# A change to a kernel

A Trainium2 kernel in Tile for eight cores. Each change is traced through the code before it is run; then its result is given, and at the end why.

## The inputs

From the reference program:

~~~python
kernel_name = 'mk_prb_d1_jaxref_r4_4ffff2'
~~~

The reference program's inputs, by name, type and shape, before any split over the cores:

~~~text
L0_attn_x: bfloat16 [16, 512, 256]
L0_attn_log_lambda: bfloat16 [64]
L0_attn_B_w: bfloat16 [64, 256]
L0_attn_C_w: bfloat16 [256, 64]
L0_attn_D_skip: bfloat16 [256]
L0_attn_ssm_norm_w: bfloat16 [256]
L0_attn_ffn_norm_w: bfloat16 [256]
L0_attn_w1: bfloat16 [688, 256]
L0_attn_w2: bfloat16 [256, 688]
L0_attn_w3: bfloat16 [688, 256]
L0_ffn_gate_w: bfloat16 [32, 256]
L0_ffn_gate_bias: bfloat16 [32]
L0_ffn_w_gate: bfloat16 [32, 128, 256]
L0_ffn_w_up: bfloat16 [32, 128, 256]
L0_ffn_w_down: bfloat16 [32, 256, 128]
L0_ffn_sh_gate: bfloat16 [256, 256]
L0_ffn_sh_up: bfloat16 [256, 256]
L0_ffn_sh_down: bfloat16 [256, 256]
~~~

## The kernel

This version passes the check below.

~~~python
import contextlib
import concourse.bass as bass
from concourse import mybir
from concourse.masks import make_identity
BF = mybir.dt.bfloat16
F32 = mybir.dt.float32
ALU = mybir.AluOpType
ACT = mybir.ActivationFunctionType
AX = mybir.AxisListType
P = 128
D = 256
NE = 32
FF = 688
NJ = 8
BLOCKS = [(0, 4), (4, 3), (7, 1)]
CORES = ("core_a", "core_b", "hbm")
GROUP = [list(range(8))]
def input_shard_spec():
    return {"L0_attn_x": (CORES, None, None)}
def kernel(tc, ins, outs):
    nc = tc.nc
    v, s, g, pe, sp = nc.vector, nc.scalar, nc.gpsimd, nc.tensor, nc.sync
    i = {k.replace("L0_", ""): a[tuple([slice(None)] * len(a.shape))] for k, a in ins.items()}
    out = outs[0][:, :, :].flatten_outer_dims()
    x = i["attn_x"].flatten_outer_dims()
    with contextlib.ExitStack() as st:
        const = st.enter_context(tc.sbuf_pool(name="const", bufs=1))
        wp = st.enter_context(tc.sbuf_pool(name="weights", bufs=1))
        act = st.enter_context(tc.sbuf_pool(name="act", bufs=1))
        tmp = st.enter_context(tc.sbuf_pool(name="tmp", bufs=3))
        work = st.enter_context(tc.sbuf_pool(name="work", bufs=4))
        apool = st.enter_context(tc.sbuf_pool(name="apool", bufs=12))
        cbp = st.enter_context(tc.sbuf_pool(name="cbp", bufs=9))
        dram = st.enter_context(tc.tile_pool(name="dram", bufs=1, space=bass.MemoryType.DRAM))
        pacc = st.enter_context(tc.psum_pool(name="pacc", bufs=1))
        pgu = st.enter_context(tc.psum_pool(name="pgu", bufs=4))
        psm = st.enter_context(tc.psum_pool(name="psm", bufs=2))
        x_sb = act.tile([P, NJ, D], BF, name="x_sb")
        xv = x.rearrange("(j p) d -> p j d", p=P)
        s.dma_start(out=x_sb[:, 0:2, :], in_=xv[:, 0:2, :])
        s.dma_start(out=x_sb[:, 2:4, :], in_=xv[:, 2:4, :])
        shg = wp.tile([P, 2, 256], BF, name="shg")
        shu = wp.tile([P, 2, 256], BF, name="shu")
        shd = wp.tile([P, 2, 256], BF, name="shd")
        gT = wp.tile([P, 2, NE], BF, name="gT")
        xT = act.tile([P, 2, 1024], BF, name="xT")
        BwT = wp.tile([P, 2, 64], BF, name="BwT")
        sp.dma_start_transpose(out=xT[:, :, 0:512], in_=x[0:512, :])
        sp.dma_start_transpose(out=gT[:], in_=i["ffn_gate_w"])
        sp.dma_start_transpose(out=shg[:], in_=i["ffn_sh_gate"])
        sp.dma_start_transpose(out=shu[:], in_=i["ffn_sh_up"])
        s.dma_start(out=x_sb[:, 4:8, :], in_=xv[:, 4:8, :])
        ident = const.tile([P, P], BF, name="ident")
        make_identity(nc, ident[:])
        ones = const.tile([P, 512], BF, name="ones")
        v.memset(ones[:], 1.0)
        mhalf = const.tile([P, 4], F32, name="mhalf")
        v.memset(mhalf[:], -0.5)
        warm = const.tile([P, 1], F32, name="warm")
        s.activation(out=warm[:], in_=ones[:, 0:1], func=ACT.Silu)
        lam = const.tile([64, 1], BF, name="lam")
        bias = const.tile([P, NE], BF, name="bias")
        s.dma_start(out=bias[:], in_=i["ffn_gate_bias"].rearrange("(o e) -> o e", o=1).to_broadcast([P, NE]))
        ssw = const.tile([P, 2], BF, name="ssw")
        ffw = const.tile([P, 2], BF, name="ffw")
        dsk = const.tile([P, D], BF, name="dsk")
        ssb = const.tile([P, D], BF, name="ssb")
        Cw = wp.tile([P, 2, 64], BF, name="Cw")
        w2r = wp.tile([P, 2, 48], BF, name="w2r")
        s.dma_start(out=lam[:], in_=i["attn_log_lambda"].rearrange("(n o) -> n o", o=1))
        s.dma_start(out=ssw[:], in_=i["attn_ssm_norm_w"].rearrange("(c p) -> p c", p=P))
        g.dma_start(out=dsk[:], in_=i["attn_D_skip"].rearrange("(o e) -> o e", o=1).to_broadcast([P, D]))
        g.dma_start(out=ssb[:], in_=i["attn_ssm_norm_w"].rearrange("(o e) -> o e", o=1).to_broadcast([P, D]))
        g.dma_start(out=Cw[:], in_=i["attn_C_w"].rearrange("(c p) n -> p c n", p=P))
        g.dma_start(out=ffw[:], in_=i["attn_ffn_norm_w"].rearrange("(c p) -> p c", p=P))
        g.dma_start(out=w2r[:], in_=i["attn_w2"].rearrange("(c p) f -> p c f", p=P)[:, :, 640:688])
        FP = 6 * P
        w1T = wp.tile([P, 2, FP], BF, name="w1T")
        w3T = wp.tile([P, 2, FP], BF, name="w3T")
        w2T = wp.tile([P, 6, D], BF, name="w2T")
        wgv = i["ffn_w_gate"].rearrange("e i h -> (e i) h")
        wuv = i["ffn_w_up"].rearrange("e i h -> (e i) h")
        wdv = i["ffn_w_down"].rearrange("e h i -> (e h) i")
        NW = 8
        EW = NE // NW
        wg, wu, wd = [], [], []
        for k in range(NW):
            a = wp.tile([P, 2, EW * P], BF, name=f"wg{k}")
            sp.dma_start_transpose(out=a[:], in_=wgv[k * EW * P:(k + 1) * EW * P, :])
            b = wp.tile([P, 2, EW * P], BF, name=f"wu{k}")
            sp.dma_start_transpose(out=b[:], in_=wuv[k * EW * P:(k + 1) * EW * P, :])
            if k == 0:
                sp.dma_start_transpose(out=shd[:], in_=i["ffn_sh_down"])
            c = wp.tile([P, 1, EW * D], BF, name=f"wd{k}")
            sp.dma_start_transpose(out=c[:], in_=wdv[k * EW * D:(k + 1) * EW * D, :])
            wg.append(a)
            wu.append(b)
            wd.append(c)
            if k == 1:
                sp.dma_start_transpose(out=xT[:, :, 512:1024], in_=x[512:1024, :])
                sp.dma_start_transpose(out=BwT[:], in_=i["attn_B_w"])
        sp.dma_start_transpose(out=w1T[:, :, 0:FF], in_=i["attn_w1"])
        sp.dma_start_transpose(out=w3T[:, :, 0:FF], in_=i["attn_w3"])
        sp.dma_start_transpose(out=w2T[:, 0:5, :], in_=i["attn_w2"][:, 0:640])
        wps = psm.tile([P, 512], F32, name="wps", tag="sm")
        for k in range(8):
            pe.matmul(wps[:], lhsT=ones[:, 0:P], rhs=ones[:], start=True, stop=True)
        mv = const.tile([P, NJ, 2], F32, name="mv")
        rstd = const.tile([P, NJ], F32, name="rstd")
        ve = const.tile([P, NJ], F32, name="ve")
        xn = act.tile([P, NJ, D], BF, name="xn")
        xnT = act.tile([P, 2, 1024], BF, name="xnT")
        def ln(j0, n):
            for j in range(j0, j0 + n):
                bs = tmp.tile([P, 6], F32, name="bs")
                v.bn_stats(out=bs[:], in_=x_sb[:, j, :])
                v.bn_aggr(out=mv[:, j, :], in_=bs[:])
            js = slice(j0, j0 + n)
            v.tensor_scalar_add(ve[:, js], mv[:, js, 1], 1e-5)
            g.tensor_tensor(out=rstd[:, js], in0=ve[:, js], in1=mhalf[:, 0:n], op=ALU.pow)
            for j in range(j0, j0 + n):
                v.tensor_scalar(out=xn[:, j, :], in0=x_sb[:, j, :], scalar1=mv[:, j, 0:1], scalar2=rstd[:, j:j + 1],
                                op0=ALU.subtract, op1=ALU.mult)
        def transposed(dst, src, j0, n, scale=None):
            pt = psm.tile([P, 2, n, P], BF, name="pt", tag="sm")
            for k in range(n):
                for c in range(2):
                    pe.transpose(pt[:, c, k, :], src[:, j0 + k, c * P:(c + 1) * P], ident[:])
            for c in range(2):
                d = dst[:, c, j0 * P:(j0 + n) * P]
                sv = pt[:, c, :, :].rearrange("p a b -> p (a b)")
                if scale is not None:
                    s.activation(out=d, in_=sv, func=ACT.Copy, scale=scale[:, c:c + 1])
                elif c == 0 or j0 >= 4:
                    s.copy(out=d, in_=sv)
                else:
                    v.tensor_copy(d, sv)
        ln(0, 2)
        ln(2, 2)
        wsum = const.tile([P, NE], F32, name="wsum")
        bias5 = const.tile([P, NE], F32, name="bias5")
        v.tensor_scalar_add(bias5[:], bias[:], 0.5)
        cd = [dram.tile([NE, 512], BF, name=f"cd{h}") for h in range(2)]
        BIG = 1e30
        sh3 = [P, 4, NE]
        def b3(a, n):
            return a.unsqueeze(2).to_broadcast([P, 4, n])
        def e3(a):
            return a.unsqueeze(1).to_broadcast(sh3)
        def route_steps(h):
            js = slice(4 * h, 4 * h + 4)
            R = {}
            def t(name, shape, dt=F32):
                R[name] = act.tile(shape, dt, name=f"{name}{h}", tag=f"r_{name}")
                return R[name]
            def s0():
                if h == 0:
                    ws = psm.tile([P, NE], F32, name="ws", tag="sm")
                    for c in range(2):
                        pe.matmul(ws[:], lhsT=ones[:, 0:P], rhs=gT[:, c, :], start=(c == 0), stop=(c == 1))
                    v.tensor_copy(wsum[:], ws[:])
                lg = psm.tile(sh3, F32, name="lg", tag="sm")
                for k in range(4):
                    j = 4 * h + k
                    for c in range(2):
                        pe.matmul(lg[:, k, :], lhsT=xT[:, c, j * P:(j + 1) * P], rhs=gT[:, c, :], start=(c == 0), stop=(c == 1))
                R["lg"] = lg
            def s1():
                lg = R["lg"]
                mw = t("mw", sh3)
                g.tensor_tensor(out=mw[:], in0=e3(wsum[:]), in1=b3(mv[:, js, 0], NE), op=ALU.mult)
                v.tensor_tensor(out=mw[:], in0=lg[:], in1=mw[:], op=ALU.subtract)
                v.tensor_tensor(out=mw[:], in0=mw[:], in1=b3(rstd[:, js], NE), op=ALU.mult)
                th = t("th", sh3)
                s.activation(out=th[:], in_=mw[:], func=ACT.Tanh, scale=0.5)
                scores = t("scores", sh3)
                g.tensor_scalar(out=scores[:], in0=th[:], scalar1=0.5, scalar2=0.5, op0=ALU.mult, op1=ALU.add)
                sc = t("sc", sh3)
                v.scalar_tensor_tensor(out=sc[:], in0=th[:], scalar=0.5, in1=e3(bias5[:]), op0=ALU.mult, op1=ALU.add)
            def s2():
                scp = R["sc"][:].rearrange("p j (g a b) -> p (j g) a b", a=2, b=2)
                hi = t("hi", [P, 32, 2])
                pr = t("pr", [P, 32, 2])
                v.tensor_tensor(out=hi[:], in0=scp[:, :, :, 0], in1=scp[:, :, :, 1], op=ALU.max)
                v.tensor_tensor(out=pr[:], in0=scp[:, :, :, 0], in1=scp[:, :, :, 1], op=ALU.add)
                gs = t("gs", [P, 32])
                g2 = t("g2", [P, 32])
                v.tensor_tensor(out=gs[:], in0=hi[:, :, 0], in1=hi[:, :, 1], op=ALU.add)
                v.tensor_tensor(out=g2[:], in0=pr[:, :, 0], in1=pr[:, :, 1], op=ALU.max)
                v.tensor_tensor(out=gs[:], in0=gs[:], in1=g2[:], op=ALU.max)
                gm = t("gm", [P, 32])
                gtop = t("gtop", [P, 4, 8])
                for k in range(4):
                    v.max(out=gtop[:, k, :], in_=gs[:, k * 8:(k + 1) * 8])
                v.memset(gtop[:, :, 4:8], -BIG)
                for k in range(4):
                    v.match_replace(out=gm[:, k * 8:(k + 1) * 8], in_to_replace=gtop[:, k, :], in_values=gs[:, k * 8:(k + 1) * 8],
                                    imm_value=BIG)
            def s3():
                msk = t("msk", sh3)
                v.scalar_tensor_tensor(out=msk[:].rearrange("p j (g a) -> p (j g) a", a=4),
                                       in0=R["gm"][:].unsqueeze(2).to_broadcast([P, 32, 4]), scalar=BIG,
                                       in1=R["sc"][:].rearrange("p j (g a) -> p (j g) a", a=4), op0=ALU.is_equal, op1=ALU.mult)
                top = t("top", [P, 4, 8])
                mr = t("mr", sh3)
                for k in range(4):
                    v.max(out=top[:, k, :], in_=msk[:, k, :])
                for k in range(4):
                    v.match_replace(out=mr[:, k, :], in_to_replace=top[:, k, :], in_values=msk[:, k, :], imm_value=BIG)
            def s4():
                cw = t("cw", sh3)
                v.scalar_tensor_tensor(out=cw[:], in0=R["mr"][:], scalar=BIG, in1=R["scores"][:], op0=ALU.is_equal, op1=ALU.mult)
                den = t("den", [P, 4])
                v.reduce_sum(out=den[:], in_=cw[:], axis=AX.X)
                v.tensor_scalar_add(den[:], den[:], 1e-20)
                v.reciprocal(den[:], den[:])
                comb = t("comb", sh3, BF)
                v.scalar_tensor_tensor(out=comb[:], in0=cw[:], scalar=2.5, in1=b3(den[:], NE), op0=ALU.mult, op1=ALU.mult)
                cps = psm.tile([NE, 512], BF, name="cps", tag="sm")
                for k in range(4):
                    pe.transpose(cps[:, k * P:(k + 1) * P], comb[:, k, :], ident[:])
                cT = t("cT", [NE, 512], BF)
                s.copy(out=cT[:], in_=cps[:])
                if h == 0:
                    for e4 in range(2):
                        tt = cbp.tile([P, 4, 512], BF, name="cb", tag="cb")
                        cbs[0, e4] = tt[:]
                        for k in range(4):
                            src = cT[e4 * 4 + k:e4 * 4 + k + 1, :]
                            g.dma_start(out=tt[:, k, :], in_=src.unsqueeze(1).to_broadcast([1, P, 512]))
                        if e4 == 0:
                            g.dma_start(out=cd[h][:], in_=cT[:])
                else:
                    g.dma_start(out=cd[h][:], in_=cT[:])
            return [s0, s1, s2, s3, s4]
        def load_cb(b, e4, eng):
            j0, nj = BLOCKS[b]
            T = nj * P
            t = cbp.tile([P, 2048], BF, name="cb", tag="cb")
            tv = t[:, 0:4 * T].rearrange("p (e t) -> p e t", e=4)
            h, jj = divmod(j0, 4)
            src = cd[h][e4 * 4:(e4 + 1) * 4, jj * P:jj * P + T]
            ins_ = eng.dma_start(out=tv, in_=src.unsqueeze(0).to_broadcast([P, 4, T]))
            return tv, ins_
        CwT = wp.tile([64, D], BF, name="CwT")
        dsw = const.tile([P, D], BF, name="dsw")
        lamf = const.tile([64, 1], F32, name="lamf")
        ffwf = const.tile([P, 2], F32, name="ffwf")
        v2 = const.tile([P, NJ], F32, name="v2")
        r2 = const.tile([P, NJ], F32, name="r2")
        ms = const.tile([P, NJ], F32, name="ms")
        r3 = const.tile([P, NJ], F32, name="r3")
        x2 = act.tile([P, NJ, D], F32, name="x2")
        xd = act.tile([P, 4, D], F32, name="xd")
        z = act.tile([P, NJ, D], BF, name="z")
        zT = act.tile([P, 2, 1024], BF, name="zT")
        hsT = {}
        def ssm_setup():
            s.activation(out=lamf[:], in_=lam[:], func=ACT.Tanh, scale=0.5)
            v.tensor_scalar(out=lamf[:], in0=lamf[:], scalar1=0.5, scalar2=0.5, op0=ALU.mult, op1=ALU.add)
            for c in range(2):
                v.tensor_scalar_mul(BwT[:, c, :], BwT[:, c, :], ssw[:, c:c + 1])
            g.tensor_tensor(out=dsw[:], in0=dsk[:], in1=ssb[:], op=ALU.mult)
            v.tensor_copy(ffwf[:], ffw[:])
            ctp = psm.tile([64, D], BF, name="ctp", tag="sm")
            for c in range(2):
                pe.transpose(ctp[:, c * P:(c + 1) * P], Cw[:, c, :], ident[:])
            s.copy(out=CwT[:], in_=ctp[:])
        def w2_tail():
            g.memset(w1T[:, :, FF:FP], 0.0)
            g.memset(w3T[:, :, FF:FP], 0.0)
            g.memset(w2T[:, 5, :], 0.0)
            w2p = psm.tile([48, D], BF, name="w2p", tag="sm")
            for c in range(2):
                pe.transpose(w2p[:, c * P:(c + 1) * P], w2r[:, c, :], ident[:])
            s.copy(out=w2T[0:48, 5, :], in_=w2p[:])
        def r2_step(h):
            js = slice(4 * h, 4 * h + 4)
            g.tensor_tensor(out=v2[:, js], in0=rstd[:, js], in1=rstd[:, js], op=ALU.mult)
            g.tensor_tensor(out=v2[:, js], in0=v2[:, js], in1=mv[:, js, 1], op=ALU.mult)
            g.tensor_scalar(out=v2[:, js], in0=v2[:, js], scalar1=1e-6, scalar2=None, op0=ALU.add)
            g.tensor_tensor(out=r2[:, js], in0=v2[:, js], in1=mhalf[:], op=ALU.pow)
        def xd_step(h):
            for k in range(4):
                j = 4 * h + k
                g.tensor_tensor(out=xd[:, j % 4, :], in0=xn[:, j, :], in1=dsw[:], op=ALU.mult)
                g.tensor_scalar(out=xd[:, j % 4, :], in0=xd[:, j % 4, :], scalar1=r2[:, j:j + 1], scalar2=None, op0=ALU.mult)
                g.tensor_tensor(out=xd[:, j % 4, :], in0=xd[:, j % 4, :], in1=xn[:, j, :], op=ALU.add)
        def scan_step(h):
            js = slice(4 * h, 4 * h + 4)
            bu = psm.tile([P, 4, 64], F32, name="bu", tag="sm")
            for k in range(4):
                j = 4 * h + k
                for c in range(2):
                    pe.matmul(bu[:, k, :], lhsT=xnT[:, c, j * P:(j + 1) * P], rhs=BwT[:, c, :], start=(c == 0), stop=(c == 1))
            bus = act.tile([P, 4, 64], BF, name=f"bus{h}")
            v.tensor_tensor(out=bus[:], in0=bu[:], in1=r2[:, js].unsqueeze(2).to_broadcast([P, 4, 64]), op=ALU.mult)
            bt = psm.tile([64, 512], BF, name="bt", tag="sm")
            for k in range(4):
                pe.transpose(bt[:, k * P:(k + 1) * P], bus[:, k, :], ident[:])
            hsT[h] = act.tile([64, 512], BF, name=f"hsT{h}")
            v.tensor_tensor_scan(out=hsT[h][:], data0=lamf[:].to_broadcast([64, 512]), data1=bt[:], initial=0.0,
                                 op0=ALU.mult, op1=ALU.add)
        def x2_step(j):
            h, k = divmod(j, 4)
            yp = psm.tile([P, D], F32, name="yp", tag="sm")
            pe.matmul(yp[:], lhsT=hsT[h][:, k * P:(k + 1) * P], rhs=CwT[:], start=True, stop=True)
            v.tensor_tensor(out=x2[:, j, :], in0=xd[:, j % 4, :], in1=yp[:], op=ALU.add)
            sq = tmp.tile([P, D], F32, name="sq")
            s.activation(out=sq[:], in_=x2[:, j, :], func=ACT.Square, accum_out=ms[:, j:j + 1])
        def z_step(h):
            js = slice(4 * h, 4 * h + 4)
            g.tensor_scalar(out=ms[:, js], in0=ms[:, js], scalar1=1.0 / D, scalar2=1e-6, op0=ALU.mult, op1=ALU.add)
            g.tensor_tensor(out=r3[:, js], in0=ms[:, js], in1=mhalf[:], op=ALU.pow)
            for k in range(4):
                j = 4 * h + k
                s.activation(out=z[:, j, :], in_=x2[:, j, :], func=ACT.Copy, scale=r3[:, j:j + 1])
        def base_step(h):
            for k in range(4):
                j = 4 * h + k
                g.tensor_tensor(out=x2[:, j, :], in0=x2[:, j, :], in1=x_sb[:, j, :], op=ALU.add)
        units = []
        for k in range(2):
            units.append(dict(wg=lambda c, k=k: shg[:, c, k * P:(k + 1) * P], wu=lambda c, k=k: shu[:, c, k * P:(k + 1) * P],
                              wd=shd[:, k, :], src=xnT, c=None))
        for e in range(NE):
            q, r = divmod(e, EW)
            units.append(dict(wg=lambda c, q=q, r=r: wg[q][:, c, r * P:(r + 1) * P], wu=lambda c, q=q, r=r: wu[q][:, c, r * P:(r + 1) * P],
                              wd=wd[q][:, 0, r * D:(r + 1) * D], src=xnT, c=e))
        for f in range(6):
            units.append(dict(wg=lambda c, f=f: w1T[:, c, f * P:(f + 1) * P], wu=lambda c, f=f: w3T[:, c, f * P:(f + 1) * P],
                              wd=w2T[:, f, :], src=zT, c=None))
        order = {1: units[0:2] + units[2:34] + units[34:40],
                 4: units[2:34] + units[0:2] + units[34:36] + units[36:40]}
        r0 = route_steps(0)
        r1 = route_steps(1)
        cbs = {}
        last_pool = []
        def cb_load(b, es, eng):
            for e4 in es:
                cbs[b, e4], ii = load_cb(b, e4, eng)
                last_pool.append(ii)
        bg = {
            (0, 2): [r0[4], lambda: cb_load(0, range(2, 8), g)],
            (0, 9): [lambda: ln(4, 2)],
            (0, 10): [lambda: ln(6, 2)],
            (0, 11): [ssm_setup, lambda: r2_step(0)],
            (0, 12): [lambda: xd_step(0)],
            (0, 13): [lambda: transposed(xnT, xn, 4, 4)],
            (0, 14): [lambda: scan_step(0)],
            (0, 16): [lambda: x2_step(0)],
            (0, 17): [lambda: x2_step(1)],
            (0, 18): [lambda: x2_step(2)],
            (0, 19): [lambda: x2_step(3)],
            (0, 21): [lambda: z_step(0), w2_tail],
            (0, 23): [lambda: transposed(zT, z, 0, 4, ffwf), lambda: base_step(0)],
            (0, 25): [r1[0], r1[1]],
            (0, 27): [r1[2]],
            (0, 29): [r1[3]],
            (0, 31): [r1[4], lambda: cb_load(1, range(0, 8), g)],
            (0, 33): [lambda: r2_step(1), lambda: xd_step(1)],
            (1, 2): [lambda: scan_step(1)],
            (1, 4): [lambda: x2_step(4)],
            (1, 5): [lambda: x2_step(5)],
            (1, 6): [lambda: x2_step(6)],
            (1, 7): [lambda: x2_step(7)],
            (1, 9): [lambda: z_step(1)],
            (1, 11): [lambda: transposed(zT, z, 4, 4, ffwf), lambda: base_step(1)],
            (1, 20): [lambda: cb_load(2, range(0, 8), g)],
        }
        r0[0]()
        transposed(xnT, xn, 0, 2)
        transposed(xnT, xn, 2, 2)
        r0[1]()
        r0[2]()
        r0[3]()
        last = {}
        every = [act.tile([P, 8, n, D], BF, name=f"every{b}") for b, (j0, n) in enumerate(BLOCKS)]
        mine = [act.tile([P, n, D], BF, name=f"mine{b}") for b, (j0, n) in enumerate(BLOCKS)]
        def block(b):
            j0, nj = BLOCKS[b]
            T = nj * P
            t0 = j0 * P
            G = 512 // T
            if b == 2:
                acc = [psm.tile([P, 2, D], F32, name="acc2", tag="sm")]
            else:
                acc = [pacc.tile([P, 2, D], F32, name=f"acc{b}_{k}", tag=f"acc{k}") for k in range(2)]
            us = order[G]
            nb = len(us) // G
            for ub in range(nb):
                grp = us[ub * G:(ub + 1) * G]
                with contextlib.ExitStack() as es:
                    if (b, ub) != (0, 2):
                        for ii in last.values():
                            es.enter_context(tc.issue_after(ii.ins))
                    for f in bg.get((b, ub), []):
                        f()
                gp = pgu.tile([P, G, T], F32, name="gp", tag="gu")
                up = pgu.tile([P, G, T], F32, name="up", tag="gu")
                for dst, key in ((gp, "wg"), (up, "wu")):
                    for k, u in enumerate(grp):
                        for c in range(2):
                            pe.matmul(dst[:, k, :], lhsT=u[key](c), rhs=u["src"][:, c, t0:t0 + T], start=(c == 0), stop=(c == 1))
                sg = work.tile([P, G, T], BF, name="sg", tag="sg")
                last["act"] = s.activation(out=sg[:], in_=gp[:], func=ACT.Silu)
                a = apool.tile([P, G, T], BF, name="a", tag="a")
                last["dve"] = v.tensor_tensor(out=a[:], in0=sg[:], in1=up[:], op=ALU.mult)
                if grp[0]["c"] is not None:
                    e = grp[0]["c"]
                    a2 = work.tile([P, G, T], BF, name="a2", tag="a2")
                    v.tensor_tensor(out=a2[:], in0=a[:], in1=cbs[b, e // 4][:, e % 4:e % 4 + G, :], op=ALU.mult)
                    a = a2
                for k, u in enumerate(grp):
                    ui = ub * G + k
                    for jj in range(nj):
                        pe.matmul(acc[jj // 2][:, jj % 2, :], lhsT=a[:, k, jj * P:(jj + 1) * P], rhs=u["wd"],
                                  start=(ui == 0 and jj % 2 == 0), stop=(ui == len(us) - 1), skip_group_check=True)
            for jj in range(nj):
                v.tensor_tensor(out=mine[b][:, jj, :], in0=acc[jj // 2][:, jj % 2, :], in1=x2[:, j0 + jj, :], op=ALU.add)
        ov = out.rearrange("(r j p) d -> p r j d", r=8, p=P)
        def store(cc, b, engs):
            j0, nj = BLOCKS[b]
            cc.wait_inc(cc.sems[b], 16, acquire=[every[b][:]])
            n = 8 // len(engs)
            for k, eng in enumerate(engs):
                for r in range(k * n, (k + 1) * n):
                    eng.dma_start(out=ov[:, r, j0:j0 + nj, :], in_=every[b][:, r, :, :])
        block(0)
        tc.hold_ready_signals(GROUP, last_pool[-1].ins)
        with tc.collective(replica_groups=GROUP, shared_outs=[t[:] for t in every], sems=len(BLOCKS)) as cc:
            for b in range(len(BLOCKS)):
                if b:
                    block(b)
                cc.remote_dma_broadcast_einops(every[b][:], mine[b][:], remote_sem=cc.sems[b], repeat="R p j f -> S p R j f")
            store(cc, 0, [sp])
            store(cc, 1, [sp])
            store(cc, 2, [sp, s])
~~~

## The check

Each version is built for the chip and then run in the instruction-level simulator with its race detector on. The run must end, and the outputs must be finite and agree with the reference within bounds. A version can fail by a data race, a semaphore race, a deadlock, NaN or inf, wrong values, a read of memory that it has not written, or a refusal by the build. The simulator fills memory that was never written with NaN and refuses most reads of bytes that still belong to an earlier tile. Tile gives a tile its slot at its first write; tiles of one tag take their slots in the order in which the code first writes them, while other ready work may be reordered; a deadlock over slots is found when the kernel is built.

## Change 1, to the kernel above

~~~diff
--- before.py
+++ after.py
@@ -37,7 +37,9 @@
         psm = st.enter_context(tc.psum_pool(name="psm", bufs=2))
         x_sb = act.tile([P, NJ, D], BF, name="x_sb")
         xv = x.rearrange("(j p) d -> p j d", p=P)
-        s.dma_start(out=x_sb[:, 0:2, :], in_=xv[:, 0:2, :])
+        order_pool = contextlib.ExitStack()
+        order_pool.enter_context(tc.manual_schedule(engines={mybir.EngineType.Pool}))
+        sp.dma_start(out=x_sb[:, 0:2, :], in_=xv[:, 0:2, :])
         s.dma_start(out=x_sb[:, 2:4, :], in_=xv[:, 2:4, :])
         shg = wp.tile([P, 2, 256], BF, name="shg")
         shu = wp.tile([P, 2, 256], BF, name="shu")
@@ -50,10 +52,10 @@
         sp.dma_start_transpose(out=shg[:], in_=i["ffn_sh_gate"])
         sp.dma_start_transpose(out=shu[:], in_=i["ffn_sh_up"])
         s.dma_start(out=x_sb[:, 4:8, :], in_=xv[:, 4:8, :])
+        ones = const.tile([P, 512], BF, name="ones")
+        v.memset(ones[:], 1.0)
         ident = const.tile([P, P], BF, name="ident")
         make_identity(nc, ident[:])
-        ones = const.tile([P, 512], BF, name="ones")
-        v.memset(ones[:], 1.0)
         mhalf = const.tile([P, 4], F32, name="mhalf")
         v.memset(mhalf[:], -0.5)
         warm = const.tile([P, 1], F32, name="warm")
@@ -102,9 +104,15 @@
         sp.dma_start_transpose(out=w1T[:, :, 0:FF], in_=i["attn_w1"])
         sp.dma_start_transpose(out=w3T[:, :, 0:FF], in_=i["attn_w3"])
         sp.dma_start_transpose(out=w2T[:, 0:5, :], in_=i["attn_w2"][:, 0:640])
-        wps = psm.tile([P, 512], F32, name="wps", tag="sm")
-        for k in range(8):
-            pe.matmul(wps[:], lhsT=ones[:, 0:P], rhs=ones[:], start=True, stop=True)
+        wps = pgu.tile([P, 512], F32, name="wps", tag="gu")
+        def warm_up(n, after=None):
+            with contextlib.ExitStack() as es:
+                if after is not None:
+                    es.enter_context(tc.issue_after(after.ins))
+                for k in range(n):
+                    ii = pe.matmul(wps[:], lhsT=ones[:, 0:P], rhs=ones[:], start=True, stop=True)
+            return ii
+        warm_up(8)
         mv = const.tile([P, NJ, 2], F32, name="mv")
         rstd = const.tile([P, NJ], F32, name="rstd")
         ve = const.tile([P, NJ], F32, name="ve")
@@ -125,7 +133,7 @@
             pt = psm.tile([P, 2, n, P], BF, name="pt", tag="sm")
             for k in range(n):
                 for c in range(2):
-                    pe.transpose(pt[:, c, k, :], src[:, j0 + k, c * P:(c + 1) * P], ident[:])
+                    ii = pe.transpose(pt[:, c, k, :], src[:, j0 + k, c * P:(c + 1) * P], ident[:])
             for c in range(2):
                 d = dst[:, c, j0 * P:(j0 + n) * P]
                 sv = pt[:, c, :, :].rearrange("p a b -> p (a b)")
@@ -135,6 +143,7 @@
                     s.copy(out=d, in_=sv)
                 else:
                     v.tensor_copy(d, sv)
+            return ii
         ln(0, 2)
         ln(2, 2)
         wsum = const.tile([P, NE], F32, name="wsum")
@@ -163,7 +172,7 @@
                 for k in range(4):
                     j = 4 * h + k
                     for c in range(2):
-                        pe.matmul(lg[:, k, :], lhsT=xT[:, c, j * P:(j + 1) * P], rhs=gT[:, c, :], start=(c == 0), stop=(c == 1))
+                        R["mm"] = pe.matmul(lg[:, k, :], lhsT=xT[:, c, j * P:(j + 1) * P], rhs=gT[:, c, :], start=(c == 0), stop=(c == 1))
                 R["lg"] = lg
             def s1():
                 lg = R["lg"]
@@ -232,7 +241,7 @@
                             g.dma_start(out=cd[h][:], in_=cT[:])
                 else:
                     g.dma_start(out=cd[h][:], in_=cT[:])
-            return [s0, s1, s2, s3, s4]
+            return [s0, s1, s2, s3, s4, R]
         def load_cb(b, e4, eng):
             j0, nj = BLOCKS[b]
             T = nj * P
@@ -280,8 +289,8 @@
             g.tensor_tensor(out=v2[:, js], in0=v2[:, js], in1=mv[:, js, 1], op=ALU.mult)
             g.tensor_scalar(out=v2[:, js], in0=v2[:, js], scalar1=1e-6, scalar2=None, op0=ALU.add)
             g.tensor_tensor(out=r2[:, js], in0=v2[:, js], in1=mhalf[:], op=ALU.pow)
-        def xd_step(h):
-            for k in range(4):
+        def xd_step(h, ks=range(4)):
+            for k in ks:
                 j = 4 * h + k
                 g.tensor_tensor(out=xd[:, j % 4, :], in0=xn[:, j, :], in1=dsw[:], op=ALU.mult)
                 g.tensor_scalar(out=xd[:, j % 4, :], in0=xd[:, j % 4, :], scalar1=r2[:, j:j + 1], scalar2=None, op0=ALU.mult)
@@ -308,11 +317,12 @@
             v.tensor_tensor(out=x2[:, j, :], in0=xd[:, j % 4, :], in1=yp[:], op=ALU.add)
             sq = tmp.tile([P, D], F32, name="sq")
             s.activation(out=sq[:], in_=x2[:, j, :], func=ACT.Square, accum_out=ms[:, j:j + 1])
-        def z_step(h):
+        def r3_step(h):
             js = slice(4 * h, 4 * h + 4)
             g.tensor_scalar(out=ms[:, js], in0=ms[:, js], scalar1=1.0 / D, scalar2=1e-6, op0=ALU.mult, op1=ALU.add)
             g.tensor_tensor(out=r3[:, js], in0=ms[:, js], in1=mhalf[:], op=ALU.pow)
-            for k in range(4):
+        def z_step(h, ks):
+            for k in ks:
                 j = 4 * h + k
                 s.activation(out=z[:, j, :], in_=x2[:, j, :], func=ACT.Copy, scale=r3[:, j:j + 1])
         def base_step(h):
@@ -342,35 +352,42 @@
                 last_pool.append(ii)
         bg = {
             (0, 2): [r0[4], lambda: cb_load(0, range(2, 8), g)],
-            (0, 9): [lambda: ln(4, 2)],
-            (0, 10): [lambda: ln(6, 2)],
-            (0, 11): [ssm_setup, lambda: r2_step(0)],
-            (0, 12): [lambda: xd_step(0)],
+            (0, 4): [lambda: r2_step(0), lambda: xd_step(0, [0])],
+            (0, 9): [ssm_setup, lambda: ln(4, 2), lambda: xd_step(0, [1])],
+            (0, 10): [lambda: ln(6, 2), lambda: xd_step(0, [2, 3])],
+            (0, 12): [lambda: scan_step(0)],
             (0, 13): [lambda: transposed(xnT, xn, 4, 4)],
-            (0, 14): [lambda: scan_step(0)],
-            (0, 16): [lambda: x2_step(0)],
-            (0, 17): [lambda: x2_step(1)],
-            (0, 18): [lambda: x2_step(2)],
-            (0, 19): [lambda: x2_step(3)],
-            (0, 21): [lambda: z_step(0), w2_tail],
-            (0, 23): [lambda: transposed(zT, z, 0, 4, ffwf), lambda: base_step(0)],
-            (0, 25): [r1[0], r1[1]],
-            (0, 27): [r1[2]],
+            (0, 15): [lambda: x2_step(0)],
+            (0, 16): [lambda: x2_step(1)],
+            (0, 17): [lambda: x2_step(2)],
+            (0, 18): [lambda: x2_step(3)],
+            (0, 20): [lambda: r3_step(0)],
+            (0, 21): [w2_tail],
+            (0, 22): [lambda: z_step(0, [0])],
+            (0, 23): [lambda: z_step(0, [1])],
+            (0, 24): [lambda: z_step(0, [2])],
+            (0, 25): [lambda: z_step(0, [3]), r1[0], r1[1]],
+            (0, 27): [lambda: transposed(zT, z, 0, 4, ffwf), r1[2]],
             (0, 29): [r1[3]],
             (0, 31): [r1[4], lambda: cb_load(1, range(0, 8), g)],
-            (0, 33): [lambda: r2_step(1), lambda: xd_step(1)],
+            (0, 33): [lambda: base_step(0), lambda: r2_step(1), lambda: xd_step(1)],
             (1, 2): [lambda: scan_step(1)],
             (1, 4): [lambda: x2_step(4)],
             (1, 5): [lambda: x2_step(5)],
             (1, 6): [lambda: x2_step(6)],
             (1, 7): [lambda: x2_step(7)],
-            (1, 9): [lambda: z_step(1)],
-            (1, 11): [lambda: transposed(zT, z, 4, 4, ffwf), lambda: base_step(1)],
+            (1, 9): [lambda: r3_step(1)],
+            (1, 11): [lambda: z_step(1, [0, 1])],
+            (1, 12): [lambda: z_step(1, [2, 3])],
+            (1, 14): [lambda: transposed(zT, z, 4, 4, ffwf), lambda: base_step(1)],
             (1, 20): [lambda: cb_load(2, range(0, 8), g)],
         }
         r0[0]()
-        transposed(xnT, xn, 0, 2)
-        transposed(xnT, xn, 2, 2)
+        warm_up(4, r0[5]["mm"])
+        t0_ = transposed(xnT, xn, 0, 2)
+        warm_up(1, t0_)
+        t1_ = transposed(xnT, xn, 2, 2)
+        warm_up(1, t1_)
         r0[1]()
         r0[2]()
         r0[3]()
@@ -427,6 +444,7 @@
                 for r in range(k * n, (k + 1) * n):
                     eng.dma_start(out=ov[:, r, j0:j0 + nj, :], in_=every[b][:, r, :, :])
         block(0)
+        order_pool.close()
         tc.hold_ready_signals(GROUP, last_pool[-1].ins)
         with tc.collective(replica_groups=GROUP, shared_outs=[t[:] for t in every], sems=len(BLOCKS)) as cc:
             for b in range(len(BLOCKS)):
~~~

### Trace

**Step 1. The hunks in order.**
- Hunk 1: opens `tc.manual_schedule(engines={mybir.EngineType.Pool})`, and moves the load of `x_sb[:, 0:2, :]` from `s` to `sp`.
- Hunk 2: `ones` and its memset move ahead of `ident`.
- Hunk 3: `wps` goes from `psm` tag `sm` (2 banks) to `pgu` tag `gu` (4 banks); `warm_up(n, after)` is new.
- Hunks 4 and 5: `transposed` returns its last transpose.
- Hunks 6 and 7: `R["mm"]` keeps the last logit matmul, and the route list gains `R` at index 5.
- Hunk 8: `xd_step(h, ks)` takes a list.
- Hunk 9: `z_step` splits into `r3_step(h)` and `z_step(h, ks)`.
- Hunk 10: the `bg` table is re-timed, and warm-up matmuls go between the transposes.
- Hunk 11: `order_pool.close()` after `block(0)`.

**Step 2. The first load on `sp`.** `sp.dma_start(out=x_sb[:, 0:2, :], ...)` is a plain copy, which the Trainium skill's DMA page allows from SP. The reader, `v.bn_stats(... in_=x_sb[:, j, :])`, takes its ordering from the tile dependency. The other two loads write columns 2:4 and 4:8, which are disjoint. This closes on the ranges.

**Step 3. `ones` before `ident`.** Does anything read `ones` early? The first readers are `warm` and the warm-up matmuls, both later than `v.memset(ones[:], 1.0)`. `make_identity` writes only `ident`. Nothing is lost.

**Step 4. `wps` in tag `gu`.** Size is 512 × 4 = 2048 bytes, one bank, the same as `gp` with G·T = 512. Banks stay at 2 (`acc0`, `acc1`) + 4 + 2 = 8. `wps` is first written by `warm_up(8)`, ahead of every `gp`. Its last access is the third later `warm_up(1, t1_)`, still before `block(0)`. At ub 0 `gp` and `up` take two more banks, at ub 1 `gp` takes the fourth, and `up` needs the bank of `wps`. Could that wait for ever? The last writer of `wps` depends on `t1_`, `ones` and the earlier `wps` matmuls, and `t1_` depends on `xn`, `ident` and a slot of `psm` tag `sm`, none of which needs another `gu` bank. The release therefore comes. No engine reads `wps`, and each matmul has `start=True`, so its contents do not matter.

**Step 5. New names.** `r0[5]["mm"]` is read after `r0[0]()`, and `s0` sets `R["mm"]` in its k loop, last trip k = 3, c = 1. `t0_` and `t1_` come from `return ii`, bound by n = 2, c = 1. `r1` is indexed only 0 to 4. The `issue_after` edges point backwards in program order, so among themselves they form no cycle. That `pe.transpose` returns an instruction with `.ins` is not visible in the printed lines; `last["act"]` shows the form for another engine only.

**Step 6. `xd_step` in its new places.** The new table has `(0, 4): [lambda: r2_step(0), lambda: xd_step(0, [0])]` and `(0, 9): [ssm_setup, lambda: ln(4, 2), lambda: xd_step(0, [1])]`. Inputs of `xd_step(0, [0])`, with j = 0:
- `xn[:, 0, :]`: written by `ln(0, 2)` before the block. Present.
- `r2[:, 0:1]`: written by `r2_step(0)` just ahead, from `rstd`, `mv` and `mhalf`, all written. Present.
- `xd[:, 0, :]`: written by the first of the three operations before the other two read it. Present.
- `dsw[:]`: read by `g.tensor_tensor(out=xd[:, j % 4, :], in0=xn[:, j, :], in1=dsw[:], op=ALU.mult)`.

Who writes `dsw`? The only line is `g.tensor_tensor(out=dsw[:], in0=dsk[:], in1=ssb[:], op=ALU.mult)`, inside `ssm_setup`. `dsw = const.tile(...)` is an allocation without a write.

**Step 7. Is `ssm_setup` called earlier?** It appears in the table once, at `(0, 9)`. The step functions called before `block(0)` are `ln`, `r0[0]`, `warm_up`, `transposed`, `r0[1]`, `r0[2]`, `r0[3]`; none calls it. The loop runs ub = 0, 1, 2, 3, 4 in order, so the lambda at ub 4 is traced five trips before the writer at ub 9. In the earlier table `ssm_setup` stood at `(0, 11)` and `xd_step(0)` at `(0, 12)`, so the writer came first; the re-timing reversed that.

**Step 8. Can scheduling repair it?** Dependencies follow the traced order, so the read at ub 4 has no earlier write to depend on, and the write at ub 9 becomes an overwrite after a read. Both are on Pool, whose order is now fixed by `manual_schedule`, so the read goes first on every schedule. `dsw` is a bufs=1 const tile under its own tag, and its slot is given only at its first write. The read thus meets bytes that nothing has written as `dsw`. If it were let through, NaN would enter `xd[:, 0, :]`, then `x2`, and the output; the read itself comes earlier.

**Step 9. Remaining table entries.** `scan_step(0)` at 12 needs `BwT` scaled and `lamf`, both from `ssm_setup` at 9. `x2_step` at 15 to 18 needs `CwT`, from 9, and `xd` rows 0 to 3, traced at 4, 9 and 10. `r3_step(0)` at 20 precedes `z_step` at 22 to 25, and `zT` at 27 follows all four. With G = 1, the `zT` units begin at ub 34. `base_step(0)` at 33 changes `x2` after `z` has read it and before `mine`. For block 1, `r3` at 9, `z` at 11 and 12, `zT` at 14; with T = 384, G = 1 and 40 units, `zT` is read from ub 34. All of these keep their order.

**Step 10. Pool order and the `cb` slots.** Block 0 takes 8 of 9 slots. `cb_load(1, range(0, 8), g)` at ub 31 takes one free slot and seven released by e4 = 0 to 6, whose last use is ub 2 + 27 = 29 (order G = 1 puts two shared units first). Those multiplies need nothing queued later on Pool, so fixed order makes no cycle there.

**Step 11. Weighing.** The premature read of `dsw` is certain and lies early in block 0; no other fault was followed to an end. The forecast is a failure as a read of memory never written. Less likely labels for the same fault are a refusal by the builder, a stall over the slotless tile, or NaN downstream.

Verdict before the run: it reads memory that it has not written, or goes out of bounds (chance of passing: 3 in 100).

### Result

The version read memory that it had not written, or went out of bounds.

~~~text
concourse.bass_interp.WorkerFailure: Worker process crashed during simulation: 1 (exit code 1), 2 (exit code 1), 3 (exit code 1), 4 (exit code 1), 5 (exit code 1), 6 (exit code 1), 7 (exit code 1), 8 (exit code 1)
Worker 1 raised RuntimeError: Attempt to read data for sbuf tensor dsw_266 (id: 64) accessed memory that's uninitialized
(The other workers' errors are in this exception's `raised`, and on stderr.)
~~~

## Why change 1 failed

Another version passed the same check. Against the failing version:

~~~diff
--- before.py
+++ after.py
@@ -264,12 +264,13 @@
         z = act.tile([P, NJ, D], BF, name="z")
         zT = act.tile([P, 2, 1024], BF, name="zT")
         hsT = {}
+        def dsw_step():
+            g.tensor_tensor(out=dsw[:], in0=dsk[:], in1=ssb[:], op=ALU.mult)
         def ssm_setup():
             s.activation(out=lamf[:], in_=lam[:], func=ACT.Tanh, scale=0.5)
             v.tensor_scalar(out=lamf[:], in0=lamf[:], scalar1=0.5, scalar2=0.5, op0=ALU.mult, op1=ALU.add)
             for c in range(2):
                 v.tensor_scalar_mul(BwT[:, c, :], BwT[:, c, :], ssw[:, c:c + 1])
-            g.tensor_tensor(out=dsw[:], in0=dsk[:], in1=ssb[:], op=ALU.mult)
             v.tensor_copy(ffwf[:], ffw[:])
             ctp = psm.tile([64, D], BF, name="ctp", tag="sm")
             for c in range(2):
@@ -352,7 +353,7 @@
                 last_pool.append(ii)
         bg = {
             (0, 2): [r0[4], lambda: cb_load(0, range(2, 8), g)],
-            (0, 4): [lambda: r2_step(0), lambda: xd_step(0, [0])],
+            (0, 4): [dsw_step, lambda: r2_step(0), lambda: xd_step(0, [0])],
             (0, 9): [ssm_setup, lambda: ln(4, 2), lambda: xd_step(0, [1])],
             (0, 10): [lambda: ln(6, 2), lambda: xd_step(0, [2, 3])],
             (0, 12): [lambda: scan_step(0)],
~~~

The message names `dsw_266`, so the tensor is settled; the reading instruction is not printed. The code leaves one candidate.

The changed table has `(0, 4): [lambda: r2_step(0), lambda: xd_step(0, [0])]`. There `xd_step` runs `g.tensor_tensor(out=xd[:, j % 4, :], in0=xn[:, j, :], in1=dsw[:], op=ALU.mult)` for j = 0. The only write of `dsw`, the product of `dsk` and `ssb`, stands inside `ssm_setup`, called once, at `(0, 9)`. The read is traced five trips before the write. The deciding rule comes from the code and the stated behaviour of Tile: dependencies follow traced order, so the read waits for no write. The write traced later is a write after that read, which Tile orders behind the read, so it does not go first. The simulator refuses the bytes.

The repair moves the product into `dsw_step` and puts that first in the list at `(0, 4)`, before `xd_step(0, [0])`. The write now precedes every read, which cures the fault and does not merely silence the check.

A chip would be harmed too (not run): `xd[:, 0, :]` would be built from whatever those bytes held, and `x2_step(0)` carries it into `x2[:, 0, :]`, which reaches the output through `mine`. Rows 1 to 3 read `dsw` after the write.

The trace in hindsight. Steps 6 to 8 decided it: the sole writer of `dsw` was located, its single call found at `(0, 9)`, and the reader at `(0, 4)`; 9 − 4 = 5 trips, as stated.

Recounted: PSUM 2 + 4 + 2 = 8 banks; the second `up` is the fifth `gu` tile and needs the bank of `wps`; expert 27 falls at ub 29; `zT` units begin at ub 34.

Step 5 left open whether `pe.transpose` returns something with `.ins`. The passing version keeps `warm_up(1, t0_)`, so that doubt is settled. It also keeps the `gu` tile of step 4 and the Pool order of step 10, and neither stalls. The stall over a slotless tile that step 11 held possible did not occur.

To carry over. When a table of deferred steps is re-timed, list for each step moved earlier every tile it reads, and find the entry that first writes each one. A write bundled in a setup function that moved less far is easily left behind the read.
